# A change to a kernel

A Trainium2 kernel in raw Bass. Each change is traced through the code before it is run; then its result is given, and at the end why.

## The inputs

The reference program's inputs, by name, type and shape:

~~~text
x: float32 [8, 256, 512]
pos_BxS: int32 [8, 256]
cond_2048: float32 [8, 512]
mask_1x1xSxS_ff0: float32 [1, 1, 256, 256]
L0_cond_ln1_w: float32 [512]
L0_cond_ln1_tw: float32 [512, 512]
L0_cond_ln2_w: float32 [512]
L0_cond_ln2_tw: float32 [512, 512]
L0_cond_Wq: float32 [512, 512]
L0_cond_Wk: float32 [64, 512]
L0_cond_Wv: float32 [64, 512]
L0_cond_Wo: float32 [512, 512]
L0_cond_Wg: float32 [2048, 512]
L0_cond_Wu: float32 [2048, 512]
L0_cond_Wd: float32 [512, 2048]
L1_cond_Wqkv: float32 [1536, 512]
L1_cond_q_bias: float32 [512]
L1_cond_v_bias: float32 [512]
L1_cond_scale_mul_log: float32 [1, 16, 1, 1]
L1_cond_Wproj: float32 [512, 512]
L1_cond_bproj: float32 [512]
L1_cond_Wada: float32 [3072, 512]
L1_cond_bada: float32 [3072]
L1_cond_Wfc1: float32 [2048, 512]
L1_cond_bfc1: float32 [2048]
L1_cond_Wfc2: float32 [512, 2048]
L1_cond_bfc2: float32 [512]
L2_cond_W_ada: float32 [1024, 512]
L2_cond_b_ada: float32 [1024]
L2_cond_Wq: float32 [512, 512]
L2_cond_Wkd: float32 [128, 512]
L2_cond_Wku: float32 [128, 128]
L2_cond_Wvu: float32 [128, 128]
L2_cond_Wo: float32 [512, 512]
L3_cond_W1: float32 [8, 64, 256]
L3_cond_b1: float32 [8, 256]
L3_cond_W2: float32 [8, 256, 64]
L3_cond_b2: float32 [8, 64]
L3_cond_emb_W: float32 [512, 1024]
L3_cond_emb_b: float32 [1024]
L3_cond_ln_g: float32 [512]
L3_cond_ln_b: float32 [512]
L3_cond_out_W: float32 [512, 512]
L3_cond_out_b: float32 [512]
~~~

## The kernel

This version passes the check below. Parts that the changes do not touch are left out, as marked.

~~~python
import math
from contextlib import ExitStack
import concourse.bass as bass
import numpy as np
from concourse import mybir
F32 = mybir.dt.float32
F32R = mybir.dt.float32r
I32 = mybir.dt.int32
ACT = mybir.ActivationFunctionType
ALU = mybir.AluOpType
AX = mybir.AxisListType.X
TOK = 2048
NB = 4
ADA_TILES = 48
COLS = {}
def _cols():
    at = 0
    for name, n in (("ln1_w", 4), ("ln2_w", 4), ("bada1", 24), ("bproj", 4), ("q_bias", 4), ("bfc1", 16),
                    ("bfc2", 4), ("bada2", 8), ("emb_b", 8), ("ln_g", 4), ("ln_b", 4), ("out_b", 4),
                    ("b1", 16), ("b2", 4), ("sml", 4), ("invf", 1), ("eps6", 1), ("eps5", 1)):
        COLS[name] = at
        at += n
    return at
NCOL = _cols()
UNIT = 2048
class Queue:
    def __init__(self, sem):
        self.sem, self.n, self.items, self.seen = sem, 0, [], {}
    def wait(self, *tokens):
        for t in tokens:
            if t is None:
                continue
            if isinstance(t, list):
                self.wait(*t)
                continue
            sem, value = t
            if self.seen.get(id(sem), 0) < value:
                self.seen[id(sem)] = value
                self.items.append((None, sem, value))
    def __call__(self, fn, *tokens):
        self.wait(*tokens)
        self.n += 1
        self.items.append((fn, self.sem, 1))
        return (self.sem, self.n)
    def quiet(self, fn, *tokens):
        self.wait(*tokens)
        self.items.append((fn, None, 0))
    def dma(self, fn, sem, count, *tokens):
        self.wait(*tokens)
        self.items.append((fn, sem, 16))
        return (sem, 16 * count)
    def run(self, eng):
        for fn, sem, value in self.items:
            if fn is None:
                eng.wait_ge(sem, value)
            else:
                ins = fn(eng)
                if sem is not None:
                    ins.then_inc(sem, value)
class Ring:
    def __init__(self, bufs):
        self.bufs, self.free, self.at = bufs, [[] for _ in bufs], 0
    def take(self):
        n = len(self.bufs)
        idle = [i for i in range(n) if self.free[(self.at + i) % n] is not None]
        assert idle, "all in use"
        k = (self.at + idle[0]) % n
        self.at = (k + 1) % n
        free, self.free[k] = self.free[k], None
        return k, self.bufs[k], free
def halves(ap):
    return ap.rearrange("p (b s) -> p b s", b=2)
def program(nc, xT, pos, condT, biasd, cols, vbrow, consts, tab2, wpack, adaw, out):
    ctx = ExitStack()
    with ctx:
        def sb(name, shape, dt=F32, st=ctx):
            return st.enter_context(nc.sbuf_tensor(name, shape, dt))
        def sem(name):
            return ctx.enter_context(nc.semaphore(name))
        P, A, D, G, S = (Queue(sem(n)) for n in ("s_pe", "s_act", "s_dve", "s_pool", "s_sp"))
        X = sb("X", [128, 4, TOK])
        W = sb("W", [128, 4, 2, UNIT], F32R)
        ST = sb("ST", [128, 2, 512])
        T = sb("T", [128, 2, 512])
        MEAN = sb("MEAN", [128, 512])
        RSTD = sb("RSTD", [128, 512])
        FB = sb("FB", [128, 3, 512])
        ident = sb("ident", [128, 128])
        ones = sb("ones", [128, 128])
        bd32 = sb("bd32", [128, 128])
        rotm = sb("rotm", [128, 2, 128])
        CV = sb("CV", [128, NCOL])
        ADA = sb("ADA", [128, ADA_TILES, 8])
        CT = sb("CT", [128, 2, 4, 8])
        GB = sb("GB", [128, 4, 8])
        SM = sb("SM", [128, 4])
        NM = sb("NM", [128, 4, 12])
        R4 = sb("R4", [128, 8])
        R16 = sb("R16", [128, 2, 2, 16])
        mhalf = sb("mhalf", [128, 16])
        banks = [ctx.enter_context(nc.psum_tensor(f"B{i}", [128, 512], F32)) for i in range(8)]
        SP = Ring(banks[0:4])
        TP = Ring(banks[4:6])
        DP = Ring(banks[6:8])
        F = Ring([FB[:, i, :] for i in range(3)])
        NMR = Ring([NM[:, i, :] for i in range(4)])
        def col(name, i=0):
            return CV[:, COLS[name] + i:COLS[name] + i + 1]
        s_c, s_x, s_o = sem("s_c"), sem("s_x"), sem("s_o")
        nconst = [0]
        def const(dst, src):
            nconst[0] += 1
            return S.dma(lambda e: e.dma_start(dst, src), s_c, nconst[0])
        const(ident[:, :], consts[0])
        const(bd32[:, :], consts[1])
        const(rotm[:, 0, :], consts[2])
        const(rotm[:, 1, :], consts[3])
        const(CV[:, :], cols)
        T_CONST = const(CT[:, 0, :, :], condT)
        xload = []
        for n in range(NB):
            sx = sem(f"s_x{n}")
            xload.append(S.dma(lambda e, n=n: e.dma_start(X[:, :, 512 * n:512 * n + 512], xT[:, :, 512 * n:512 * n + 512]),
                               sx, 1))
        G(lambda e: e.memset(mhalf[:, :], -0.5))
        T_ONES = G(lambda e: e.memset(ones[:, :], 1.0))
        T_SILU = A(lambda e: e.activation(CT[:, 1, :, :], CT[:, 0, :, :], ACT.Silu), T_CONST)
        for q in (P, A, D, G):
            q.wait(T_CONST, T_ONES)
        s_st = [sem("s_st0"), sem("s_st1")]
        st_n = [0, 0]
        stage = Ring([ST[:, i, :] for i in range(2)])
        wready, wfree = {}, [None] * 4
        def stage_load(src):
            k, buf, free = stage.take()
            st_n[k] += 1
            return k, buf, S.dma(lambda e: e.dma_start(buf, src), s_st[k], st_n[k], *free)
        def load(u, pieces=4):
            s = u % 4
            for p in range(pieces):
                k, buf, t = stage_load(wpack[:, u * UNIT + 512 * p:u * UNIT + 512 * p + 512])
                hi, lo = (W[:, s, i, 512 * p:512 * p + 512] for i in (0, 1))
                th = G(lambda e, hi=hi, buf=buf: e.tensor_scalar(hi, buf, 1.0, 0.0, ALU.mult, ALU.add), t, wfree[s])
                tl = G(lambda e, hi=hi, lo=lo, buf=buf: e.tensor_tensor(lo, buf, hi.bitcast(F32), ALU.subtract), th)
                stage.free[k] = [tl]
            wready[u] = tl
        def wv(u, off, k, n, c0, c1):
            a = off + k * n
            return tuple(W[:, u % 4, i, a + c0:a + c1] for i in (0, 1))
        ada_tok = {}
        def ada(j):
            k, buf, t = stage_load(adaw[:, 512 * j:512 * j + 512])
            kb, bank, free = DP.take()
            which = 1 if (8 <= j < 32 or j >= 40) else 0
            for c in range(4):
# ... lines 156 to 171 left out
            ada_tok[j] = td
        def product(bank, parts, x_w_ready, n=512, closes=True):
            P.wait(*x_w_ready)
            last = len(parts) - 1
            for i, (w, x) in enumerate(parts):
                P.quiet(lambda e, w=w, x=x, i=i: e.matmul(bank, w[0], x[0], start=(i == 0), stop=False))
                P.quiet(lambda e, w=w, x=x: e.matmul(bank, w[0], x[1], start=False, stop=False))
                fn = lambda e, w=w, x=x, i=i: e.matmul(bank, w[1], x[0], start=False, stop=(i == last))
                if i < last:
                    P.quiet(fn)
            return P(fn)
        def split(hi, lo, src, ready, ehi=None, elo=None):
            if ehi is A:
                th = A(lambda e: e.activation(hi, src, ACT.Copy), *ready)
            else:
                th = D(lambda e: e.tensor_copy(hi, src), *ready)
            q = elo or D
            tl = q(lambda e: e.tensor_tensor(lo, src, hi.bitcast(F32), ALU.subtract), th, *ready)
            return [th, tl]
        norm_free = {"T0": [], "T1": [], "MEAN": [], "RSTD": [], "R4": []}
        def total(ready):
            k, bank, free = DP.take()
            tp = P(lambda e: e.matmul(bank[:, :], ones[:, :], T[:, 0, :], start=True, stop=True), *ready, *free)
            return k, bank, tp
        def norm_stats(src, ready, centred, eps):
# ... lines 197 to 224 left out
            k, bank, free = DP.take()
            P.wait(prev, *free)
            for m in range(4):
                tp = P(lambda e, m=m, bank=bank: e.matmul(bank[:, m:m + 1], T[:, 0, 128 * m:128 * m + 128], ones[:, 0:1],
# ... lines 229 to 235 left out
            k, bank, free = DP.take()
            P.wait(t, *free)
            for m in range(4):
                tp = P(lambda e, m=m, bank=bank: e.matmul(
# ... lines 240 to 246 left out
        def norm_final(src, hdst, n, scale_j, shift_j, free, toks, act=None):
            tr, tm = norm_free["stats"]
            for c in range(4):
# ... lines 250 to 255 left out
                if shift_j is None:
                    for b in range(2):
                        sc = ADA[:, scale_j + c, 2 * n + b:2 * n + b + 1]
                        h = slice(256 * b, 256 * b + 256)
                        t2 = D(lambda e, f=f, s=s, sc=sc, h=h: e.scalar_tensor_tensor(
                            f[:, h], s[:, h], sc, RSTD[:, h], ALU.mult, ALU.mult), t, *ff)
                    tl = [t2]
                else:
                    t = D(lambda e, f=f, s=s: e.tensor_tensor(f, s, RSTD[:, :], ALU.mult), t, *ff)
                    for b in range(2):
                        sc = ADA[:, scale_j + c, 2 * n + b:2 * n + b + 1]
                        sh = ADA[:, shift_j + c, 2 * n + b:2 * n + b + 1]
                        h = slice(256 * b, 256 * b + 256)
                        t2 = A(lambda e, f=f, sc=sc, sh=sh, h=h: e.activation(
                            f[:, h], f[:, h], act or ACT.Identity, bias=sh, scale=sc), t)
                    tl = [t2]
                hi, lo = hdst(c)
                sp = split(hi, lo, f, tl + free, None, G)
                F.free[k] = sp
                toks += sp
                norm_free["MEAN"] = norm_free["RSTD"] = toks[-2:]
                yield
        def run(steps):
            for _ in steps:
                pass
        def xs(n):
            return lambda c: X[:, c, 512 * n:512 * n + 512]
        xready = [[xload[n]] for n in range(NB)]
        def attention(L, u0, hfree0, prefetch, hook):
            st = ExitStack()
            nh = 2 if L == 0 else 4
            hd = 64 if L == 0 else 32
            with st:
                H = sb(f"H_{L}", [128, 2, 4, 512], F32R, st)
                Q = sb(f"Q_{L}", [128, 2, 2, 512], F32R, st)
                KB = sb(f"KB_{L}", [128, 2, 2, nh, 256], F32R, st)
                CX = sb(f"CX_{L}", [128, 2, 4, 512], F32R, st)
                KH = sb(f"KH_{L}", [128, 2, 512], F32R, st)
                V = sb(f"V_{L}", [128, 2, 4, 128], F32, st)
                SS = sb(f"SS_{L}", [128, 3, nh, 256], F32, st)
                PT = sb(f"PT_{L}", [128, 2, 2, nh, 128], F32, st)
                TB = sb(f"TB_{L}", [128, 2, 512], F32, st)
            CK = W[:, (u0 + 1) % 4, :, 1024:1536]
            eps = 1e-5 if L == 2 else 1e-6
            scale_j = {0: 0, 1: 16, 2: 32}[L]
            shift_j = {0: None, 1: 24, 2: 36}[L]
            hfree, hready = list(hfree0), {}
            def nstats(n):
                return norm_stats(xs(n), xready[n], L > 0, eps)
            def nfinal(n):
                for c in range(4):
                    for q in (A, D):
                        q.wait(ada_tok[scale_j + c], ada_tok[shift_j + c] if shift_j is not None else None)
                hready[n] = []
                yield from norm_final(xs(n), lambda c: (H[:, 0, c, :], H[:, 1, c, :]), n, scale_j, shift_j,
                                      list(hfree), hready[n])
            run(nstats(0))
            run(nfinal(0))
            yield
            barrier = [(q.sem, q.n) for q in (P, A, D, G)]
            for q in (P, A, D, G, S):
                q.wait(*barrier)
            tz = G(lambda e: e.memset(KB[:, :, :, :, :].rearrange("p a b c d -> p (a b c d)").bitcast(F32), 0.0))
            s_tb = sem(f"s_tb{L}")
            ttb = None
            if L == 1:
                S.dma(lambda e: e.dma_start(TB[:, 0, :].rearrange("p (a k) -> p a k", a=2),
                                            biasd.rearrange("(a p) k -> p a k", p=128)), s_tb, 1)
                ttb = S.dma(lambda e: e.dma_start(TB[:, 1, :], vbrow), s_tb, 2)
            if L == 2:
                S.dma(lambda e: e.dma_start(TB[:, 0, :], tab2[0]), s_tb, 1)
                ttb = S.dma(lambda e: e.dma_start(TB[:, 1, :], tab2[1]), s_tb, 2)
            tab = {"ready": [ttb], "free": []}
            npos = [0]
            def trig(n):
                kf, f, ff = F.take()
                npos[0] += 1
                t = S.dma(lambda e: e.dma_start(f.bitcast(I32),
                                                pos[0:1, 512 * n:512 * n + 512].broadcast_to([128, 512])),
                          s_tb, npos[0], *ff)
                kg, g, gf = F.take()
                t = D(lambda e: e.tensor_copy(g, f.bitcast(I32)), t, *gf)
                t = D(lambda e: e.tensor_scalar(g, g, col("invf"), None, ALU.mult), t)
                big = 12582912.0
                t = D(lambda e: e.tensor_scalar(f, g, 1.0 / (2 * math.pi), big, ALU.mult, ALU.add), t)
                t = D(lambda e: e.tensor_scalar(f, f, big, None, ALU.subtract), t)
                for c in TWO_PI:
                    t = D(lambda e, c=c: e.scalar_tensor_tensor(g, f, -c, g, ALU.mult, ALU.add), t)
                t1 = D(lambda e: e.tensor_scalar(f, g, PI, -PI, ALU.min, ALU.max), t)
                ts = A(lambda e: e.activation(TB[:, 1, :], f, ACT.Sin), t1, *tab["free"])
                t = D(lambda e: e.tensor_scalar(g, g, math.pi / 2, None, ALU.add), t)
                t = D(lambda e: e.tensor_scalar(f, g, PI, -2 * math.pi, ALU.is_gt, ALU.mult), t, ts)
                t = D(lambda e: e.tensor_tensor(g, g, f, ALU.add), t)
                t = D(lambda e: e.tensor_scalar(g, g, PI, -PI, ALU.min, ALU.max), t)
                tc = A(lambda e: e.activation(TB[:, 0, :], g, ACT.Sin), t)
                F.free[kf], F.free[kg] = [t, ts], [tc]
                tab["ready"] = [ts, tc]
            qslot = Ring([Q[:, i, :, :] for i in range(2)])
            vslot = Ring([V[:, i, :, :] for i in range(2)])
            kbfree = [[tz], [tz]]
            qr, vr, kr = {}, {}, [None, None]
            khfree, khr = [], [None]
            r16free = [[], []]
            hp = [(H[:, 0, c, :], H[:, 1, c, :]) for c in range(4)]
            def rope(bank, tp, kb):
                kf, f, ff = F.take()
                tf = A(lambda e: e.activation(f, bank[:, :], ACT.Copy), tp, *ff)
                DP.free[kb] = [tf]
                k2, b2, fr2 = DP.take()
                t2 = P(lambda e: e.matmul(b2[:, :], rotm[:, 0 if L == 0 else 1, :], f, start=True, stop=True), tf, *fr2)
                kg, g, gf = F.take()
                if L == 0:
                    cos, sin = halves(TB[:, 0, :]), halves(TB[:, 1, :])
                else:
                    cos, sin = (TB[:, 0, 256 * x:256 * x + 256].unsqueeze(1).broadcast_to([128, 2, 256]) for x in (0, 1))
                td = D(lambda e: e.tensor_tensor(halves(g), halves(b2[:, :]), sin, ALU.mult), t2, *tab["ready"], *gf)
                DP.free[k2] = [td]
                tc = G(lambda e: e.tensor_tensor(halves(f), halves(f), cos, ALU.mult), t2, *tab["ready"])
                t = D(lambda e: e.tensor_tensor(f, f, g, ALU.add), td, tc)
                F.free[kg] = [t]
                tab["free"] = [td, tc]
                return kf, f, t
            def unit_norm(bank, tp, kb, bias, smc, x):
                kf, f, ff = F.take()
                kg, g, gf = F.take()
                if bias is None:
                    tf = A(lambda e: e.activation(f, bank[:, :], ACT.Copy), tp, *ff)
                    tg = A(lambda e: e.activation(g, bank[:, :], ACT.Square), *gf)
                else:
                    tf = A(lambda e: e.activation(f, bank[:, :], ACT.Identity, bias=bias), tp, *ff)
                    tg = A(lambda e: e.activation(g, bank[:, :], ACT.Square, bias=bias), *gf)
                DP.free[kb] = [tf, tg]
                k2, b2, fr2 = DP.take()
                P.wait(tg, *fr2)
                for m in range(4):
                    t2 = P(lambda e, m=m: e.matmul(b2[:, 4 * m:4 * m + 4], g[:, 128 * m:128 * m + 128],
                                                   bd32[:, 0:128:32], start=True, stop=True))
                r0, r1 = R16[:, x, 0, :], R16[:, x, 1, :]
                td = D(lambda e: e.tensor_scalar(r0, b2[:, 0:16], 1e-24, None, ALU.max), t2, *r16free[x])
                DP.free[k2] = [td]
                tg = G(lambda e: e.tensor_tensor(r1, r0, mhalf[:, :], ALU.pow), td, *r16free[x])
                r16free[x] = [A(lambda e: e.activation(g.rearrange("p (a d) -> p a d", d=32),
                                                       r1.unsqueeze(2).broadcast_to([128, 16, 32]), ACT.Copy), tg, t2)]
                yield
                k3, b3, fr3 = DP.take()
                P.wait(*r16free[x], *fr3)
                for m in range(4):
                    t3 = P(lambda e, m=m: e.matmul(b3[:, 128 * m:128 * m + 128],
                                                   g[:, 128 * m:128 * m + 128], ident[:, :], start=True, stop=True))
                F.free[kg] = [t3]
                t = D(lambda e: e.scalar_tensor_tensor(f, f, smc, b3[:, :], ALU.mult, ALU.mult), t3, tf, T_SM)
                DP.free[k3] = [t]
                yield kf, f, t
            def dense(n, unit, off, ncols, c0, c1):
                kb, bank, free = DP.take()
                tp = product(bank[:, :], [(wv(unit, off, c, ncols, c0, c1), hp[c]) for c in range(4)],
                             [wready[unit], *hready[n], *free])
                return kb, bank, tp
            s_kb = [sem(f"s_kb{L}{i}") for i in range(2)]
            nkb = [0, 0]
            def fill(b):
                for x in range(nh):
                    p = slice(hd * x, hd * x + hd)
                    nkb[b] += 1
                    t = S.dma(lambda e, p=p, x=x: e.dma_start(
                    KB[p, b, :, x, :].bitcast(F32), KH[p, :, 256 * b:256 * b + 256].bitcast(F32)),
                              s_kb[b], nkb[b], *kbfree[b], *khr[0])
                kr[b] = [t]
                khfree.append(t)
            def piece_q(n, t):
                kb, bank, tp = dense(n, u0, 0, 512, 128 * t, 128 * t + 128)
                if L == 1:
                    un = unit_norm(bank, tp, kb, col("q_bias", t), SM[:, t:t + 1], 0)
                    next(un)
                    yield
                    kf, f, tq = next(un)
                else:
                    kf, f, tq = rope(bank, tp, kb)
                ks, q, qf = qslot.take()
                tk = split(q[:, 0, :], q[:, 1, :], f, [tq, *qf], None, G)
                F.free[kf] = tk
                qr[n, t] = (ks, q, tk)
            def piece_k(n, t):
                if L == 1:
                    kb, bank, tp = dense(n, u0 + 1, 0, 512, 128 * t, 128 * t + 128)
                    un = unit_norm(bank, tp, kb, None, 1.0, 1)
                    next(un)
                    yield
                    kf, f, tq = next(un)
                elif L == 0:
                    kb, bank, tp = dense(n, u0 + 1, 0, 128, 0, 128)
                    kf, f, tq = rope(bank, tp, kb)
                else:
                    kb, bank, tp = dense(n, u0 + 1, 0, 128, 0, 128)
                    tk = split(CK[:, 0, :], CK[:, 1, :], bank[:, :], [tp, *ckfree], A)
                    DP.free[kb] = tk
                    ckr[0] = tk
                    yield
                    kb, bank, free = DP.take()
                    tp = product(bank[:, :], [(wv(u0 + 1, 512, 0, 128, 0, 128), (CK[:, 0, :], CK[:, 1, :]))],
                                 [*tk, *free])
                    kf, f, tq = rope(bank, tp, kb)
                khr[0] = split(KH[:, 0, :], KH[:, 1, :], f, [tq, *khfree], None, G)
                khfree.clear()
                F.free[kf] = khr[0]
            def piece_v(n, t):
                kb, bank, free = DP.take()
                vc = 64 if L == 0 else 128
                for m in range(4):
                    dst = bank[:, m * vc:m * vc + vc]
                    tk = slice(128 * m, 128 * m + 128)
                    if L == 2:
                        parts = [((CK[:, 0, tk], CK[:, 1, tk]), wv(u0 + 1, 640, 0, 128, 0, 128))]
                        tp = product(dst, parts, [*ckr[0], *free])
                        ckfree[:] = [tp]
                    else:
                        w = [wv(u0 + 1, 512, c, 64, 0, 64) if L == 0 else
                             wv(u0 + 2, 0, c, 512, 128 * t, 128 * t + 128) for c in range(4)]
                        parts = [((H[:, 0, c, tk], H[:, 1, c, tk]), w[c]) for c in range(4)]
                        tp = product(dst, parts, [wready[u0 + 1 if L == 0 else u0 + 2], *hready[n], *free])
                ks, v, vf = vslot.take()
                vs = bank[:, 0:4 * vc].rearrange("p (m d) -> p m d", m=4)
                if L == 1:
                    vb = TB[:, 1, 128 * t:128 * t + 128].unsqueeze(1).broadcast_to([128, 4, 128])
                    tv = D(lambda e: e.tensor_tensor(v, vs, vb, ALU.add), tp, ttb, *vf)
                else:
                    tv = A(lambda e: e.activation(v[:, :, 0:vc], vs, ACT.Copy), tp, *vf)
                DP.free[kb] = [tv]
                vr[n, t] = (ks, v, tv)
            ckfree, ckr = [], [None]
            sslot = Ring([SS[:, i, :, :] for i in range(3)])
            sr = {}
            sc = {0: 0.125, 1: 1.0, 2: 1.0 / math.sqrt(32.0)}[L]
            def unit(i):
                return i // 8, (i // 2) % 4, i % 2
            def keys(qt):
                return 128 if L == 2 and qt == 0 else 256
            def scores(i, qt):
                n, t, b = unit(i)
                ks, q, tq = qr[n, t]
                w = keys(qt)
                per = 512 // w
                qs = slice(256 * b + 128 * qt, 256 * b + 128 * qt + 128)
                srcs, tps, bks = [], [], []
                for j in range(nh // per):
                    kb, bank, free = SP.take()
                    bks.append(kb)
                    kk = [KB[:, b, x, per * j:per * j + per, 0:w] for x in (0, 1)]
                    tps.append(product(bank[:, :].rearrange("p (h k) -> p h k", h=per),
                                       [((q[:, 0, qs], q[:, 1, qs]), kk)], [*kr[b], *tq, *free]))
                    srcs += [bank[:, w * x:w * x + w] for x in range(per)]
                if qt == 1:
                    kbfree[b] = [tps[-1]]
                    if b == 1:
                        qslot.free[ks] = [tps[-1]]
                k3, s, sf = sslot.take()
                kn, nm, nf = NMR.take()
                if L == 0:
                    tm = D(lambda e: e.reduce_max(nm[:, 0:2], bank[:, :].rearrange("p (h k) -> p h k", h=2), AX),
                           tps[-1], *nf)
                else:
                    bias = TB[:, 0, 256 * qt:256 * qt + w] if L == 1 else TB[:, 1, 256 * qt:256 * qt + w]
                    for h in range(nh):
                        tm = D(lambda e, h=h: e.tensor_tensor_reduce(
                            out=s[:, h, 0:w], in0=srcs[h], in1=bias, scale=1.0, scalar=-3.0e38, op0=ALU.add,
                            op1=ALU.max, accum_out=nm[:, h:h + 1]), tps[h // per], ttb, *sf, *nf)
                    for kb in bks:
                        SP.free[kb] = [tm]
                tn = D(lambda e: e.tensor_scalar(nm[:, 4:4 + nh], nm[:, 0:nh], -sc, None, ALU.mult), tm)
                for h in range(nh):
                    src = srcs[h] if L == 0 else s[:, h, 0:w]
                    te = A(lambda e, h=h, src=src: e.activation(s[:, h, 0:w], src, ACT.Exp, bias=nm[:, 4 + h:5 + h],
                                                               scale=sc, accum_out=nm[:, 8 + h:9 + h]), tn, *sf)
                if L == 0:
                    for kb in bks:
                        SP.free[kb] = [te]
                return k3, s, kn, nm, te
            def normalise(i, qt, state):
                k3, s, kn, nm, te = state
                w = keys(qt)
                tr = D(lambda e: e.reciprocal(nm[:, 0:nh], nm[:, 8:8 + nh]), te)
                for h in range(nh):
                    tg = G(lambda e, h=h: e.tensor_scalar(s[:, h, 0:w], s[:, h, 0:w], nm[:, h:h + 1], 1.0,
                                                          ALU.mult, ALU.mult), tr)
                NMR.free[kn] = [tg]
                sr[i, qt] = (k3, s, tg)
            pslot = Ring([PT[:, i, :, :, :] for i in range(2)])
            pr = {}
            def turn(i, qt):
# ... lines 545 to 548 left out
                per = 4 // nh
                P.wait(ts)
                for k0 in range(0, kts, per):
                    kb, bank, free = TP.take()
                    P.wait(*free)
                    for x in range(per):
                        for h in range(nh):
# ... lines 556 to 568 left out
            def values(i, qt):
                n, t, b = unit(i)
                kv, v, tv = vr[n, t if L == 1 else 0]
                kb, bank, free = DP.take()
                kp, p, toks = pr[i, qt]
                kts = keys(qt) // 128
                P.wait(tv, *free, *toks)
                for kt in range(kts):
                    for h in range(nh):
                        vcol = slice(0, 64) if L == 0 else slice(32 * h, 32 * h + 32)
                        tp = P(lambda e, h=h, vcol=vcol, kt=kt: e.matmul(
                            bank[hd * h:hd * h + hd, 0:128], v[:, 2 * b + kt, vcol], p[:, kt, h, :],
                            start=(kt == 0), stop=(kt == kts - 1)))
                pslot.free[kp] = [tp]
                if b == 1 and qt == 1 and (L == 1 or t == 3):
                    vslot.free[kv] = [tp]
                o = slice(256 * b + 128 * qt, 256 * b + 128 * qt + 128)
                tk = split(CX[:, 0, t, o], CX[:, 1, t, o], bank[:, 0:128], [tp, *cxfree], A)
                DP.free[kb] = tk
                cxr.setdefault(n, []).extend(tk)
            uo = u0 + (3 if L == 1 else 2)
            def outp(n, m):
                kb, bank, free = DP.take()
                tp = product(bank[:, :], [(wv(uo, 0, c, 512, 128 * m, 128 * m + 128), (CX[:, 0, c, :], CX[:, 1, c, :]))
                                          for c in range(4)], [wready[uo], *cxr[n], *free])
                xb = X[:, m, 512 * n:512 * n + 512]
                if L == 1:
                    kf, f, ff = F.take()
                    for b in range(2):
                        h = slice(256 * b, 256 * b + 256)
                        g = ADA[:, 8 + m, 2 * n + b:2 * n + b + 1]
                        t = D(lambda e, h=h, g=g: e.tensor_scalar(
                            f[:, h], bank[:, h], col("bproj", m), g, ALU.add, ALU.mult), tp, ada_tok[8 + m], *ff)
                    DP.free[kb] = [t]
                    t = G(lambda e: e.tensor_tensor(xb, xb, f, ALU.add), t)
                    F.free[kf] = [t]
                else:
                    t = D(lambda e: e.tensor_tensor(xb, xb, bank[:, :], ALU.add), tp)
                    DP.free[kb] = [t]
                xready[n] = xready[n] + [t]
                cxfree[:] = [tp]
            todo = {}
            def at(h, fn):
                todo.setdefault(h, []).append(fn)
            def steps(gen, hs):
                for h in hs[:-1]:
                    at(h, lambda: next(gen, None))
                at(hs[-1], lambda: run(gen))
            for n in range(NB):
                for t in range(4):
                    s4 = 4 * (4 * n + t) - 6
                    if s4 < -2:
                        continue
                    if L == 1:
                        steps(piece_q(n, t), [s4, s4 + 1])
                        steps(piece_k(n, t), [s4 + 1, s4 + 2])
                        at(s4 + 2, lambda n=n, t=t: piece_v(n, t))
                    else:
                        steps(piece_q(n, t), [s4])
                        if t == 0:
                            steps(piece_k(n, t), [s4, s4 + 1])
                            at(s4 + 2, lambda n=n, t=t: piece_v(n, t))
                    if L == 1 or t == 0:
                        at(s4 + (2 if L == 1 else 1), lambda: fill(0))
                        at(s4 + 3, lambda: fill(1))
                if n + 1 < NB:
                    steps(nstats(n + 1), [16 * n + x for x in (1, 3, 4, 5, 6)])
                    last = 16 * n + (8 if L == 1 else 6)
                    at(last, lambda: hfree.__setitem__(slice(None), [(P.sem, P.n)]))
                    steps(nfinal(n + 1), [last, last, last + 1, last + 1])
                    if L == 0:
                        at(last + 1, lambda n=n: trig(n + 1))
                    for m in range(4):
                        at(16 * n + 16 + (m // 2) / 2, lambda n=n, m=m: outp(n, m))
            for h, units in prefetch.items():
                for u in units:
                    def pre(u=u):
                        wfree[u % 4] = (P.sem, P.n)
                        load(u)
                    at(h, pre)
            at(58, lambda: hook([(P.sem, P.n)]) if hook else None)
            if L == 0:
                trig(0)
            run(piece_q(0, 0))
            run(piece_k(0, 0))
            piece_v(0, 0)
            fill(0)
            fill(1)
            for h in range(-2, 64):
                if h + 2 < 64:
                    ij = divmod(h + 2, 2)
                    state = scores(*ij)
                for fn in todo.get(h - 0.5, []):
                    fn()
                if h >= 1:
                    values(*divmod(h - 1, 2))
                if h >= 0:
                    turn(*divmod(h, 2))
                for fn in todo.get(h, []):
                    fn()
                if h + 2 < 64:
                    normalise(*ij, state)
            values(31, 1)
            for m in range(4):
                outp(3, m)
            wfree[uo % 4] = (P.sem, P.n)
            yield
        def mlp(L, u0, hfree0, hook):
            st = ExitStack()
            with st:
                H = sb(f"HM_{L}", [128, NB, 2, 4, 512], F32R, st)
                GG = sb(f"GG_{L}", [128, 2, 2, 2, 512], F32R, st)
            scale_j = {0: 4, 1: 20}[L]
            shift_j = {0: None, 1: 28}[L]
            hready = {}
            def norm(n):
                yield from norm_stats(xs(n), xready[n], L > 0, 1e-6)
                for c in range(4):
                    for q in (A, D):
                        q.wait(ada_tok[scale_j + c], ada_tok[shift_j + c] if shift_j is not None else None)
                hready[n] = []
                yield from norm_final(xs(n), lambda c: (H[:, n, 0, c, :], H[:, n, 1, c, :]), n,
                                      scale_j, shift_j, hfree0 if n == 0 else [], hready[n])
            run(norm(0))
            yield -1
            barrier = [(q.sem, q.n) for q in (P, A, D, G)]
            for q in (P, A, D, G, S):
                q.wait(*barrier)
            gslot = Ring([GG[:, i, :, :, :] for i in range(2)])
            gr = {}
            def units(c):
                if L == 0:
                    g = u0 + (c // 2) * 3 + (0 if c % 2 == 0 else 2)
                    return (g, 0), (u0 + (c // 2) * 3 + 1, 1024 * (c % 2))
                return (u0 + c, 0), (u0 + c, 1024)
            def done(k):
                seen = set()
                for c, n in order[k + 1:]:
                    seen |= {units(c)[0][0], units(c)[1][0]}
                c, n = order[k]
                return sorted({units(c)[0][0], units(c)[1][0]} - seen)
            def up(k):
                c, n = order[k]
# ... lines 712 to 766 left out
            if L == 1:
                for m in range(4):
                    T_GB = D(lambda e, m=m: e.tensor_scalar(GB[:, m, :], ADA[:, 12 + m, :], col("bfc2", m), None, ALU.mult),
# ... lines 770 to 784 left out
        def tail(u0, hfree0):
            st = ExitStack()
            with st:
                XH = sb("XH", [128, 2, 4, 512], F32R, st)
                HH = sb("HH", [128, 2, 2, 4, 512], F32R, st)
                Z = sb("Z", [128, 2, 4, 512], F32R, st)
                Y = sb("Y", [128, 4, 512], F32, st)
# ... lines 792 to 799 left out
            def xsplit(n):
                toks = []
                for c in range(4):
                    toks.append(split(XH[:, 0, c, :], XH[:, 1, c, :], xs(n)(c), [*xready[n], *xhfree], A, G))
                xhr[n] = toks
# ... lines 805 to 824 left out
                def second(t):
                    kh, h, ht = hs[t]
                    kb, bank, free = DP.take()
                    tp = product(bank[:, :], [(wv(u0 + 1, 512 * t, m, 128, 0, 128), (h[:, 0, m, :], h[:, 1, m, :]))
                                              for m in range(4)], [wready[u0 + 1], *ht, *free])
                    hslot.free[kh] = [tp]
                    ty = A(lambda e: e.activation(Y[:, t, :], bank[:, :], ACT.Identity, bias=col("b2", t)), tp, *yfree)
                    DP.free[kb] = [ty]
                    toks.append(ty)
# ... lines 834 to 839 left out
            def znorm(n):
                yield from norm_stats(lambda c: Y[:, c, :], yr[n], True, 1e-5)
                A.wait(*tg)
                zr[n] = []
                yield from norm_final(lambda c: Y[:, c, :], lambda c: (Z[:, 0, c, :], Z[:, 1, c, :]), n, 40, 44,
                                      list(zfree), zr[n], ACT.Silu)
                yfree[:] = zr[n]
            def last(n):
                for m in range(4):
                    kb, bank, free = TP.take()
                    tp = product(bank[:, :], [(wv(u0 + 2, 0, c, 512, 128 * m, 128 * m + 128), (Z[:, 0, c, :], Z[:, 1, c, :]))
                                              for c in range(4)], [wready[u0 + 2], *zr[n], *free])
                    xb = X[:, m, 512 * n:512 * n + 512]
                    t = D(lambda e, xb=xb, bank=bank, m=m: e.scalar_tensor_tensor(
                        xb, bank[:, :], col("out_b", m), xb, ALU.add, ALU.add), tp, *xready[n])
                    TP.free[kb] = [t]
                    nout[0] += 1
                    S.dma(lambda e, xb=xb, m=m: e.dma_start(out[:, m, 512 * n:512 * n + 512], xb), s_o, nout[0], t)
                zfree[:] = [tp]
            nout = [0]
            xsplit(0)
            yield
            barrier = [(q.sem, q.n) for q in (P, A, D, G)]
            for q in (P, A, D, G, S):
                q.wait(*barrier)
            groups(0)
            for n in range(NB):
# ... lines 867 to 869 left out
                if n + 1 < NB:
                    groups(n + 1)
                last(n)
            S.wait((s_o, 16 * nout[0]))
            yield
        T_SM0 = D(lambda e: e.tensor_scalar(SM[:, :], CV[:, COLS["sml"]:COLS["sml"] + 4], math.log(100.0), None, ALU.min))
        T_SM = A(lambda e: e.activation(SM[:, :], SM[:, :], ACT.Exp), T_SM0)
        for j in range(4):
# ... lines 878 to 884 left out
        phases = {}
        def early(name, make):
            def hook(free):
                phases[name] = make(free)
                next(phases[name])
            return hook
        first = attention(0, 0, [], {54: [4], 56: [5]}, early("mlp0", lambda free: mlp(0, 3, free, hook_a1)))
        hook_a1 = early("att1", lambda free: attention(1, 15, free, {54: [19], 55: [20], 56: [21]}, hook_m1))
        hook_m1 = early("mlp1", lambda free: mlp(1, 19, free, hook_a2))
        hook_a2 = early("att2", lambda free: attention(2, 27, free, {50: [32], 54: [31]}, hook_t))
        hook_t = early("tail", lambda free: tail(30, free))
        next(first)
        next(first)
        load(6)
        nxt, jn = 7, 8
        ready = {3: None}
        for k in phases["mlp0"]:
            if jn < 40:
                ada(jn)
                jn += 1
            while nxt < 19 and _last_use(0, nxt - 4, k):
                load(nxt)
                nxt += 1
        next(phases["att1"])
        load(22)
        nxt = 23
        for k in phases["mlp1"]:
# ... lines 912 to 914 left out
            if k >= 4 and jn < 48:
                ada(jn)
                jn += 1
        next(phases["att2"])
        next(phases["tail"])
        block = ctx.enter_context(nc.Block())
        @block.sync
        def _(eng):
            S.run(eng)
        @block.gpsimd
        def _(eng):
            G.run(eng)
        @block.scalar
        def _(eng):
            A.run(eng)
        @block.vector
        def _(eng):
            D.run(eng)
        @block.tensor
        def _(eng):
            P.run(eng)
def _last_use(L, u, k):
    if L == 0:
        g, w = divmod(u - 3, 3)
        c = 2 * g + (0 if w == 0 else 1)
    else:
        c = u - 19
    return k >= {0: 5, 1: 7}.get(c, 4 * c + 3)
PI = 3.1415925
# ... lines 944 to 946 left out
TWO_PI = (_c1, _c2, _c3)
def _rows(w):
    k = w.shape[0] // 128
    return np.ascontiguousarray(w.reshape(k, 128, w.shape[1]).transpose(1, 0, 2).reshape(128, -1))
def _vec(v):
    return np.ascontiguousarray(v.reshape(-1, 128).T)
def kernel(**inputs):
# ... lines 954 to 958 left out
    def unit(*parts):
        u = np.concatenate(parts, axis=1)
        if u.shape[1] < UNIT:
            u = np.concatenate([u, np.zeros((128, UNIT - u.shape[1]), f)], axis=1)
        units.append(u)
    unit(_rows(g["L0_cond_Wq"].T))
    wk = g["L0_cond_Wk"].T
    unit(_rows(np.concatenate([wk, wk], axis=1)), _rows(g["L0_cond_Wv"].T))
# ... lines 967 to 987 left out
    unit(_rows(g["L2_cond_Wo"][:, heads].T))
    gw1 = np.zeros((4, 128, 512), f)
    gw2 = np.zeros((4, 4, 128, 128), f)
    for e in range(8):
        t, r = divmod(e, 2)
# ... lines 993 to 997 left out
    unit(_rows(g["L3_cond_out_W"]))
    wpack = np.ascontiguousarray(np.concatenate(units, axis=1))
    ada = np.concatenate([g["L0_cond_ln1_tw"].T, g["L0_cond_ln2_tw"].T, g["L1_cond_Wada"].T, g["L2_cond_W_ada"].T,
                          g["L3_cond_emb_W"]], axis=1)
    adaw = np.ascontiguousarray(ada.reshape(4, 128, ADA_TILES, 128).transpose(1, 2, 0, 3).reshape(128, -1))
    rep = np.repeat(g["L1_cond_scale_mul_log"].reshape(16), 32)
    inv = (1.0 / 10000.0 ** (np.arange(0, 64, 2, dtype=np.float64) / 64)).astype(f)
    cols = np.concatenate([
        _vec(g["L0_cond_ln1_w"]), _vec(g["L0_cond_ln2_w"]), _vec(g["L1_cond_bada"]), _vec(g["L1_cond_bproj"]),
        _vec(g["L1_cond_q_bias"]), _vec(g["L1_cond_bfc1"]), _vec(g["L1_cond_bfc2"]), _vec(g["L2_cond_b_ada"]),
        _vec(g["L3_cond_emb_b"]), _vec(g["L3_cond_ln_g"]), _vec(g["L3_cond_ln_b"]), _vec(g["L3_cond_out_b"]),
        _vec(g["L3_cond_b1"].reshape(-1)), _vec(g["L3_cond_b2"].reshape(-1)), _vec(rep),
        np.tile(inv, 4)[:, None], np.full((128, 1), 1e-6, f), np.full((128, 1), 1e-5, f)], axis=1)
    consts = np.zeros((4, 128, 128), f)
    consts[0] = np.eye(128)
    for i in range(0, 128, 32):
        consts[1, i:i + 32, i:i + 32] = 1.0
    for z, half in ((2, 32), (3, 16)):
        for m in range(128):
            if m % (2 * half) < half:
                consts[z, m + half, m] = -1.0
            else:
                consts[z, m - half, m] = 1.0
    i = np.arange(256)
    ok = ((np.abs(i[None] - i[:, None]) <= 64) | (i[None] % 64 == 0)) & (i[None] // 128 <= i[:, None] // 128)
    mask = np.where(ok, 0.0, -1e30).astype(f)
    fr = 1.0 / 10000.0 ** (np.arange(0, 32, 2, dtype=np.float64) / 32)
    ang = np.tile(fr.astype(f), 8)[:, None].astype(f) * np.arange(256, dtype=f)[None]
    ang = ang.astype(np.float64)
    tab2 = np.stack([np.concatenate([np.cos(ang), np.sin(ang)], axis=1),
                     np.concatenate([mask[0:128], mask[128:256]], axis=1)]).astype(f)
    arrays = {
        "xT": np.ascontiguousarray(g["x"].reshape(TOK, 4, 128).transpose(2, 1, 0)),
# ... lines 1031 to 1034 left out
        "vbrow": np.ascontiguousarray(np.broadcast_to(g["L1_cond_v_bias"][None], (128, 512))),
        "consts": consts, "tab2": tab2, "wpack": wpack, "adaw": adaw,
    }
    nc = bacc.Bacc("TRN2", target_bir_lowering=False, num_devices=1)
    aps = [nc.dram_tensor(f"in_{k}", a.shape, mybir.dt.from_np(a.dtype), kind="ExternalInput").ap()
           for k, a in arrays.items()]
    o = nc.dram_tensor("out_xT", (128, 4, TOK), F32, kind="ExternalOutput").ap()
    program(nc, *aps, o)
    r = run_bass_kernel_spmd(nc, [{f"in_{k}": a for k, a in arrays.items()}], core_ids=[0])
    y = r.results[0]["out_xT"]
    return np.ascontiguousarray(y.transpose(2, 1, 0)).reshape(8, 256, 512)
~~~

## The check

Each version is built for the chip and then run in the instruction-level simulator with its race detector on. The run must end, and the outputs must be finite and agree with the reference within bounds. A version can fail by a data race, a semaphore race, a deadlock, NaN or inf, wrong values, a read of memory that it has not written, or a refusal by the build. The simulator fills memory that was never written with NaN and refuses most reads of bytes that still belong to an earlier tile.

## Change 1, to the kernel above

~~~diff
--- before.py
+++ after.py
@@ -17,7 +17,7 @@
     at = 0
     for name, n in (("ln1_w", 4), ("ln2_w", 4), ("bada1", 24), ("bproj", 4), ("q_bias", 4), ("bfc1", 16),
                     ("bfc2", 4), ("bada2", 8), ("emb_b", 8), ("ln_g", 4), ("ln_b", 4), ("out_b", 4),
-                    ("b1", 16), ("b2", 4), ("sml", 4), ("invf", 1), ("eps6", 1), ("eps5", 1)):
+                    ("b1", 16), ("b2", 4), ("sml", 4), ("invf", 1), ("head", 4)):
         COLS[name] = at
         at += n
     return at
@@ -87,12 +87,9 @@
         FB = sb("FB", [128, 3, 512])
         ident = sb("ident", [128, 128])
         ones = sb("ones", [128, 128])
-        bd32 = sb("bd32", [128, 128])
-        rotm = sb("rotm", [128, 2, 128])
         CV = sb("CV", [128, NCOL])
         ADA = sb("ADA", [128, ADA_TILES, 8])
         CT = sb("CT", [128, 2, 4, 8])
-        GB = sb("GB", [128, 4, 8])
         SM = sb("SM", [128, 4])
         NM = sb("NM", [128, 4, 12])
         R4 = sb("R4", [128, 8])
@@ -100,8 +97,7 @@
         mhalf = sb("mhalf", [128, 16])
         banks = [ctx.enter_context(nc.psum_tensor(f"B{i}", [128, 512], F32)) for i in range(8)]
         SP = Ring(banks[0:4])
-        TP = Ring(banks[4:6])
-        DP = Ring(banks[6:8])
+        TP = DP = Ring(banks[4:8])
         F = Ring([FB[:, i, :] for i in range(3)])
         NMR = Ring([NM[:, i, :] for i in range(4)])
         def col(name, i=0):
@@ -112,9 +108,6 @@
             nconst[0] += 1
             return S.dma(lambda e: e.dma_start(dst, src), s_c, nconst[0])
         const(ident[:, :], consts[0])
-        const(bd32[:, :], consts[1])
-        const(rotm[:, 0, :], consts[2])
-        const(rotm[:, 1, :], consts[3])
         const(CV[:, :], cols)
         T_CONST = const(CT[:, 0, :, :], condT)
         xload = []
@@ -295,6 +288,8 @@
                 SS = sb(f"SS_{L}", [128, 3, nh, 256], F32, st)
                 PT = sb(f"PT_{L}", [128, 2, 2, nh, 128], F32, st)
                 TB = sb(f"TB_{L}", [128, 2, 512], F32, st)
+                rotm = sb(f"rotm_{L}", [128, 128], F32, st) if L != 1 else None
+                F4 = sb(f"F4_{L}", [128, 512], F32, st) if L == 1 else None
             CK = W[:, (u0 + 1) % 4, :, 1024:1536]
             eps = 1e-5 if L == 2 else 1e-6
             scale_j = {0: 0, 1: 16, 2: 32}[L]
@@ -315,6 +310,9 @@
             barrier = [(q.sem, q.n) for q in (P, A, D, G)]
             for q in (P, A, D, G, S):
                 q.wait(*barrier)
+            if L == 1:
+                F.bufs.append(F4[:, :])
+                F.free.append([])
             tz = G(lambda e: e.memset(KB[:, :, :, :, :].rearrange("p a b c d -> p (a b c d)").bitcast(F32), 0.0))
             s_tb = sem(f"s_tb{L}")
             ttb = None
@@ -325,6 +323,9 @@
             if L == 2:
                 S.dma(lambda e: e.dma_start(TB[:, 0, :], tab2[0]), s_tb, 1)
                 ttb = S.dma(lambda e: e.dma_start(TB[:, 1, :], tab2[1]), s_tb, 2)
+            if L != 1:
+                trm = S.dma(lambda e: e.dma_start(rotm[:, :], consts[1 if L == 0 else 2]), sem(f"s_rm{L}"), 1)
+                P.wait(trm)
             tab = {"ready": [ttb], "free": []}
             npos = [0]
             def trig(n):
@@ -361,8 +362,9 @@
                 kf, f, ff = F.take()
                 tf = A(lambda e: e.activation(f, bank[:, :], ACT.Copy), tp, *ff)
                 DP.free[kb] = [tf]
+                yield
                 k2, b2, fr2 = DP.take()
-                t2 = P(lambda e: e.matmul(b2[:, :], rotm[:, 0 if L == 0 else 1, :], f, start=True, stop=True), tf, *fr2)
+                t2 = P(lambda e: e.matmul(b2[:, :], rotm[:, :], f, start=True, stop=True), tf, *fr2)
                 kg, g, gf = F.take()
                 if L == 0:
                     cos, sin = halves(TB[:, 0, :]), halves(TB[:, 1, :])
@@ -374,7 +376,7 @@
                 t = D(lambda e: e.tensor_tensor(f, f, g, ALU.add), td, tc)
                 F.free[kg] = [t]
                 tab["free"] = [td, tc]
-                return kf, f, t
+                yield kf, f, t
             def unit_norm(bank, tp, kb, bias, smc, x):
                 kf, f, ff = F.take()
                 kg, g, gf = F.take()
@@ -385,11 +387,12 @@
                     tf = A(lambda e: e.activation(f, bank[:, :], ACT.Identity, bias=bias), tp, *ff)
                     tg = A(lambda e: e.activation(g, bank[:, :], ACT.Square, bias=bias), *gf)
                 DP.free[kb] = [tf, tg]
+                yield
                 k2, b2, fr2 = DP.take()
                 P.wait(tg, *fr2)
                 for m in range(4):
                     t2 = P(lambda e, m=m: e.matmul(b2[:, 4 * m:4 * m + 4], g[:, 128 * m:128 * m + 128],
-                                                   bd32[:, 0:128:32], start=True, stop=True))
+                                                   CV[:, COLS["head"]:COLS["head"] + 4], start=True, stop=True))
                 r0, r1 = R16[:, x, 0, :], R16[:, x, 1, :]
                 td = D(lambda e: e.tensor_scalar(r0, b2[:, 0:16], 1e-24, None, ALU.max), t2, *r16free[x])
                 DP.free[k2] = [td]
@@ -428,9 +431,14 @@
                     un = unit_norm(bank, tp, kb, col("q_bias", t), SM[:, t:t + 1], 0)
                     next(un)
                     yield
+                    next(un)
+                    yield
                     kf, f, tq = next(un)
                 else:
-                    kf, f, tq = rope(bank, tp, kb)
+                    ro = rope(bank, tp, kb)
+                    next(ro)
+                    yield
+                    kf, f, tq = next(ro)
                 ks, q, qf = qslot.take()
                 tk = split(q[:, 0, :], q[:, 1, :], f, [tq, *qf], None, G)
                 F.free[kf] = tk
@@ -441,10 +449,15 @@
                     un = unit_norm(bank, tp, kb, None, 1.0, 1)
                     next(un)
                     yield
+                    next(un)
+                    yield
                     kf, f, tq = next(un)
                 elif L == 0:
                     kb, bank, tp = dense(n, u0 + 1, 0, 128, 0, 128)
-                    kf, f, tq = rope(bank, tp, kb)
+                    ro = rope(bank, tp, kb)
+                    next(ro)
+                    yield
+                    kf, f, tq = next(ro)
                 else:
                     kb, bank, tp = dense(n, u0 + 1, 0, 128, 0, 128)
                     tk = split(CK[:, 0, :], CK[:, 1, :], bank[:, :], [tp, *ckfree], A)
@@ -454,7 +467,10 @@
                     kb, bank, free = DP.take()
                     tp = product(bank[:, :], [(wv(u0 + 1, 512, 0, 128, 0, 128), (CK[:, 0, :], CK[:, 1, :]))],
                                  [*tk, *free])
-                    kf, f, tq = rope(bank, tp, kb)
+                    ro = rope(bank, tp, kb)
+                    next(ro)
+                    yield
+                    kf, f, tq = next(ro)
                 khr[0] = split(KH[:, 0, :], KH[:, 1, :], f, [tq, *khfree], None, G)
                 khfree.clear()
                 F.free[kf] = khr[0]
@@ -620,20 +636,25 @@
                     if s4 < -2:
                         continue
                     if L == 1:
-                        steps(piece_q(n, t), [s4, s4 + 1])
-                        steps(piece_k(n, t), [s4 + 1, s4 + 2])
+                        steps(piece_q(n, t), [s4 - 0.5, s4, s4 + 1])
+                        steps(piece_k(n, t), [s4 + 0.5, s4 + 1, s4 + 2])
                         at(s4 + 2, lambda n=n, t=t: piece_v(n, t))
+                    elif L == 0:
+                        steps(piece_q(n, t), [s4 - 0.5, s4])
+                        if t == 0:
+                            steps(piece_k(n, t), [s4 + 0.5, s4 + 1])
+                            at(s4 + 2, lambda n=n, t=t: piece_v(n, t))
                     else:
-                        steps(piece_q(n, t), [s4])
+                        steps(piece_q(n, t), [s4 + 0.5, s4 + 1])
                         if t == 0:
-                            steps(piece_k(n, t), [s4, s4 + 1])
+                            steps(piece_k(n, t), [s4 - 0.5, s4, s4 + 1])
                             at(s4 + 2, lambda n=n, t=t: piece_v(n, t))
                     if L == 1 or t == 0:
                         at(s4 + (2 if L == 1 else 1), lambda: fill(0))
                         at(s4 + 3, lambda: fill(1))
                 if n + 1 < NB:
                     steps(nstats(n + 1), [16 * n + x for x in (1, 3, 4, 5, 6)])
-                    last = 16 * n + (8 if L == 1 else 6)
+                    last = 16 * n + {0: 6, 1: 8, 2: 7}[L]
                     at(last, lambda: hfree.__setitem__(slice(None), [(P.sem, P.n)]))
                     steps(nfinal(n + 1), [last, last, last + 1, last + 1])
                     if L == 0:
@@ -655,11 +676,11 @@
             fill(0)
             fill(1)
             for h in range(-2, 64):
+                for fn in todo.get(h - 0.5, []):
+                    fn()
                 if h + 2 < 64:
                     ij = divmod(h + 2, 2)
                     state = scores(*ij)
-                for fn in todo.get(h - 0.5, []):
-                    fn()
                 if h >= 1:
                     values(*divmod(h - 1, 2))
                 if h >= 0:
@@ -672,12 +693,17 @@
             for m in range(4):
                 outp(3, m)
             wfree[uo % 4] = (P.sem, P.n)
+            if L == 1:
+                F.bufs.pop()
+                assert F.free.pop() is not None
+                F.at %= 3
             yield
         def mlp(L, u0, hfree0, hook):
             st = ExitStack()
             with st:
                 H = sb(f"HM_{L}", [128, NB, 2, 4, 512], F32R, st)
                 GG = sb(f"GG_{L}", [128, 2, 2, 2, 512], F32R, st)
+                GB = sb(f"GB_{L}", [128, 4, 8], F32, st)
             scale_j = {0: 4, 1: 20}[L]
             shift_j = {0: None, 1: 28}[L]
             hready = {}
@@ -1007,12 +1033,10 @@
         _vec(g["L1_cond_q_bias"]), _vec(g["L1_cond_bfc1"]), _vec(g["L1_cond_bfc2"]), _vec(g["L2_cond_b_ada"]),
         _vec(g["L3_cond_emb_b"]), _vec(g["L3_cond_ln_g"]), _vec(g["L3_cond_ln_b"]), _vec(g["L3_cond_out_b"]),
         _vec(g["L3_cond_b1"].reshape(-1)), _vec(g["L3_cond_b2"].reshape(-1)), _vec(rep),
-        np.tile(inv, 4)[:, None], np.full((128, 1), 1e-6, f), np.full((128, 1), 1e-5, f)], axis=1)
-    consts = np.zeros((4, 128, 128), f)
+        np.tile(inv, 4)[:, None], np.repeat(np.eye(4, dtype=f), 32, axis=0)], axis=1)
+    consts = np.zeros((3, 128, 128), f)
     consts[0] = np.eye(128)
-    for i in range(0, 128, 32):
-        consts[1, i:i + 32, i:i + 32] = 1.0
-    for z, half in ((2, 32), (3, 16)):
+    for z, half in ((1, 32), (2, 16)):
         for m in range(128):
             if m % (2 * half) < half:
                 consts[z, m + half, m] = -1.0
~~~

### Trace

**Step 1. Hunks in order.**
- `COLS`: `eps6` and `eps5` go, `head` (4 columns) comes.
- `bd32`, `rotm` and `GB` leave the permanent set. `TP = DP = Ring(banks[4:8])` is now one ring of four banks.
- Three constant DMAs go from `s_c`.
- Attention allocates `rotm_L` (L != 1) or `F4_1` (L == 1). F grows by `F4` after the barrier, and `rotm` is loaded on a new semaphore `s_rm{L}`.
- `rope` and `unit_norm` gain a yield. The `bd32` operand becomes the CV `head` columns.
- `piece_q` and `piece_k` gain stages.
- Stage times move to half steps. `last` becomes `{0: 6, 1: 8, 2: 7}[L]`.
- Half-step functions run before `scores`.
- F shrinks at the end of L1. `GB` moves into `mlp`. The host arrays follow.

**Step 2. Constants.** `np.repeat(np.eye(4), 32, axis=0)` gives 1 at column p//32, which equals old `bd32[p, 32j]`. NCOL is 117, and `cols` gains the same 4 columns. `consts` now holds identity, half 32 and half 16. `consts[1 if L == 0 else 2]` selects 32 for L0 and 16 for L2, as before. `T_CONST` is now 16*3, matching three DMAs. Whether `norm_stats` names `eps6` lies in left-out lines; its printed argument is the number `eps`.

**Step 3. Space in L1, bytes per partition.** Permanent: X 32768, W 65536, ST+T 8192, MEAN+RSTD 4096, FB 6144, ident+ones 1024, CV 468, ADA 1536, CT 256, SM 16, NM 192, R4 32, R16 256, mhalf 64, total 120580. L1: H, KB and CX 49152, Q 8192, KH and V 8192, SS 12288, PT 8192, TB 4096, F4 2048, total 92160. The sum is 212740 against about 208 KiB = 212992. It fits by a small margin, and small rounding of CV and SM stays inside that.

**Step 4. New buffers over old phases.** Are `rotm_2` and `F4` touched before the previous phase is finished? The `rotm` DMA is on S after `q.wait(*barrier)`, and `P.wait(trm)` precedes its readers. F4 is appended after the same barrier. At the end, `F.bufs.pop()` drops F4, and mlp1 writes beyond its first 16 KiB only after its own barrier on P, A, D and G. The early norm at h=58 may use F4, but that barrier covers it. These accesses are ordered.

**Step 5. Merged bank ring.** Could a bank be retaken while its reader is active? `rope` sets `DP.free[kb] = [tf]` before yielding, and `unit_norm` sets `[tf, tg]`. Later takers pass `*free` to P. `turn` is partly left out, but it takes from the same kind of ring and waits on `*free`. All tokens belong to instructions already emitted, so no cycle arises.

**Step 6. F occupancy.** L1, s4=2: q takes two at 1.5, k takes two at 2.5, and q releases at 3, so the peak is four of four. `outp` at 16 sees only k's two held. L2, s4=10: k takes f at 10, q takes f at 10.5, and q's final takes g at 11: three of three. L0 `trig` at 16n+7 needs two and none is held. The `assert idle` is not reached by printed code.

**Step 7. Generator stages.** L1 `unit_norm` has three yields, matched by three `next(un)`; `steps` supplies three times. L2 `piece_k` has two yields before its end and times [s4-0.5, s4, s4+1]. `fill(0)` at s4+1 is appended after it. The first scores of a unit pair occur at h=s4+4, so q is ready. First trip n=0,t=1: s4=-2, and key -2.5 is fetched at h=-2. Nothing is skipped.

**Step 8. Reuse of H.** L2's dense for q(n,3) has s4=16n+6 and is now issued at key 16n+6.5, the start of h=16n+7. `last` is 16n+7, at the end of that iteration, so `hfree` records P after it. For L0 dense comes at 16n+5.5 against last 6. For L1 `piece_v(n,3)` at 16n+8 was appended before `hfree`. H is safe in all three.

**Step 9. Reuse of W: does every prefetch still follow the last read of its slot?** The prefetch tables are not in the diff, and `pre` does `wfree[u % 4] = (P.sem, P.n)` and then `load(u)`.
- L0, u0=0: {54:[4], 56:[5]}. The last q dense is at key 53.5, before 54. Closed.
- L1, u0=15: 19 shares slot 3 with 15, last q dense at 53.5, load at 54. 20 shares slot 0 with 16, last k dense at 54.5, the start of h=55, load at the end of 55. 21 shares slot 1 with 17, `piece_v` at 56 is appended first. Closed.
- L2, u0=27: 32 shares slot 0 with 28, which holds k, v weights and CK. Last use is `piece_v(3,0)` at 44, load at 50. Closed.
- L2, unit 31 shares slot 3 with 27, the q weights. n=3, t=3 gives s4 = 4*15-6 = 54. Formerly `steps(piece_q(n, t), [s4])` issued dense at 54, ahead of `pre` in the same list. Now `steps(piece_q(n, t), [s4 + 0.5, s4 + 1])` issues it at key 54.5, the start of h=55. `pre` for 31 still runs at the end of h=54.

**Step 10. Following that one.** At h=54 `wfree[3]` is P's count before q(3,3). `load(31)` puts four pieces on G, each `th` writing `W[:, 3, 0, ...]` and each `tl` writing `W[:, 3, 1, ...]`. The waits are the stage DMA, `wfree[3]` and `th`. None of them covers the dense product at h=55.

In the other direction, that product waits on `wready[27]`, `*hready[3]` and a bank's `*free`. `wready[31]` is not among them. Could an intermediate P wait order it after the load? Nothing on P lies between `pre` and the half-step call except other items of `todo[54]`. `normalise` at h=54 goes to G after the load, and P reaches its result only in `turn` at h=56. `scores` at h=55 now comes after the half-step functions.

So P reads unit 27's slot 3 while G may write unit 31 there. The engines are ordered only through semaphores, as the Trainium skill's architecture overview ("The Big Picture") states, and none orders this pair. Twelve matmuls of q(3,3) read all four row groups, columns 384 to 511 of each. Those bytes lie in all four load pieces.

**Step 11. Remaining places.** `GB` in `mlp` is written by `T_GB` in L == 1; its placement against the barrier is partly left out, and no fault is asserted. `head` as a moving operand is ordinary fp32 SBUF, written by the CV load before `T_CONST`.

**Step 12. Weighing.** The missing order between G's write of slot 3 for unit 31 and P's read of unit 27 exists on every schedule. Wrong values for q(3,3) would be a timing-dependent consequence, so they rank behind it. No build refusal or deadlock was found. The forecast is a data race on W late in attention L2.

Verdict before the run: it fails with a data race (chance of passing: 4 in 100).

### Result

The version failed with a data race.

~~~text
RaceCondition: Single-core race (core 0)
WRITE(W) without proper synchronization with prior op READ(W) which is PE instruction #9920, but this WRITE is only synchronized with PE instructions through #9918.
Prior Instruction I-23590 :  PE Matmult out=[dt.float32@B6_set:[[512, 128], [1, 512]]] in=[dt.float32r@H_2_set+2048:[[4096, 128], [1, 512]], dt.float32r@W_set+12672:[[16384, 128], [1, 128]]] start_tensor_calc=False stop_tensor_calc=False tile_size=(128, 128) tile_position=(0, 0) 
Current Instruction I-2734 :  PL TensorScalarPtr wait:S[s_pe]>=3643 out=[dt.float32r@W_set+12288:[[16384, 128], [1, 512]]] in=[dt.float32@ST_set:[[1024, 128], [1, 512]], 1, 0] op0=AluOpType.mult reverse0=False op1=AluOpType.add reverse1=False apply_transpose=False is_tensor_scalar_addr=False is_scalar_tensor_tensor=False is_tensor_tensor_scan=False negate_second_output=False  update:S[s_pool]++1
~~~

## Trying a fix

Steps 9 and 10 found it. READ #9920 at `W_set+12672` is q(3,3) reading slot 3, column 384, from unit 27. I-2734 writes `W_set+12288`, unit 31's first piece, waiting only for `s_pe` 3643, hence through #9918. The load must follow key 54.5.

~~~diff
--- before.py
+++ after.py
@@ -918,5 +918,5 @@
         hook_a1 = early("att1", lambda free: attention(1, 15, free, {54: [19], 55: [20], 56: [21]}, hook_m1))
         hook_m1 = early("mlp1", lambda free: mlp(1, 19, free, hook_a2))
-        hook_a2 = early("att2", lambda free: attention(2, 27, free, {50: [32], 54: [31]}, hook_t))
+        hook_a2 = early("att2", lambda free: attention(2, 27, free, {50: [32], 55: [31]}, hook_t))
         hook_t = early("tail", lambda free: tail(30, free))
         next(first)
~~~

At the end of h=55 `wfree[3]` holds a P count past q(3,3), whose product is issued at the start of that iteration, so G's writes follow its reads. G then waits only on P work already emitted, so no cycle appears, and no space changes. The other prefetches already follow their last reads. The remaining risk is a second fault that the race hid, such as one in the shared bank ring or in `GB`, partly behind left-out lines. Chance of passing: 89 in 100.

The patched version passed the check.

The pass confirms that `55: [31]` closes the reported pair. It cures the fault by emitting `load(31)` one iteration later, with the half-step stages kept; issuing q(3,3)'s product before `pre` at 54 would be another place. "waiting only for `s_pe` 3643" holds for PE alone: `t, wfree[s]` also names the stage DMA. The patched version was not run on a chip.

## Why change 1 failed

A release token such as `wfree[u % 4] = (P.sem, P.n)` covers only what P has been given when it is taken; the queue code sets this rule. In the original kernel `steps(piece_q(n, t), [s4])` entered `todo[54]` before `pre`, so the recorded count covered the product. A chip would be exposed too: the code has no semaphore ordering the pair, and the Trainium skill's "The Big Picture" says engines run in parallel and synchronize only through semaphores, so Pool could overwrite weights before PE reads them.

The trace in hindsight. The trace's forecast was right, and the deciding steps 9 and 10 hold. The result settles that no other semaphore covers the first load piece. The patched version passes with only the prefetch hour changed, so the check accepts the space that step 3 adds up, the merged bank ring, the F4 handling and the left-out parts touched in steps 2, 5 and 11. Those three steps rested partly on unseen lines of `norm_stats`, `turn` and `mlp`. The runs do not show whether unit 31's weights would actually reach q(3,3). No second fault appeared.

To carry over. When a change moves the last reader of a weight slot to a later key, recheck every prefetch of that slot: a release token taken as the current queue count covers only what has been emitted before it. Compare the half-hour keys with the hour in the prefetch table, for the last trip of each layer.
